# A change to a kernel

A Trainium2 kernel in raw Bass. Each change is traced through the code before it is run; then its result is given, and at the end why.

## The inputs

The reference program's inputs, by name, type and shape:

~~~text
x: float32 [8, 64, 256]
ctx_1024: float32 [8, 1601, 256]
fside_1xSxS2_0: float32 [1, 64, 1601]
L0_xattn_W1: float32 [256, 256]
L0_xattn_b1: float32 [256]
L0_xattn_W2: float32 [256, 256]
L0_xattn_b2: float32 [256]
L0_attn_Wq: float32 [256, 256]
L0_attn_Wk: float32 [256, 256]
L0_attn_Wv: float32 [256, 256]
L0_attn_Wb: float32 [16, 256]
L0_attn_Wo: float32 [256, 256]
L0_attn_conv_q: float32 [256, 4]
L0_attn_conv_k: float32 [256, 4]
L0_attn_conv_v: float32 [256, 4]
L0_attn_o_norm_w: float32 [16]
L0_ffn_gate_w: float32 [16, 256]
L0_ffn_expert_bias: float32 [16]
L0_ffn_w_gate: float32 [16, 256, 256]
L0_ffn_w_up: float32 [16, 256, 256]
L0_ffn_w_down: float32 [16, 256, 256]
L0_ffn_shared_gate_w: float32 [256, 256]
L0_ffn_shared_up_w: float32 [256, 256]
L0_ffn_shared_down_w: float32 [256, 256]
L1_xattn_w_sim: float32 [768]
L1_xattn_b_sim: float32 [1]
L1_xattn_W_qv: float32 [1024, 256]
L1_xattn_b_qv: float32 [256]
L1_attn_Wq: float32 [256, 256]
L1_attn_bq: float32 [256]
L1_attn_Wk: float32 [256, 256]
L1_attn_bk: float32 [256]
L1_attn_Wv: float32 [256, 256]
L1_attn_bv: float32 [256]
L1_attn_Wo: float32 [256, 256]
L1_attn_bo: float32 [256]
L1_ffn_Wr: float32 [8, 256]
L1_ffn_br: float32 [8]
L1_ffn_W1: float32 [8, 1024, 256]
L1_ffn_b1: float32 [8, 1024]
L1_ffn_W2: float32 [8, 256, 1024]
L1_ffn_b2: float32 [8, 256]
~~~

## The kernel

This version passes the check below. Parts that the changes do not touch are left out, as marked.

~~~python
from contextlib import ExitStack
import concourse.bass as bass
from concourse import mybir
F32 = mybir.dt.float32
F32R = mybir.dt.float32r
ALU = mybir.AluOpType
ACT = mybir.ActivationFunctionType
AX = mybir.AxisListType
P = 128
B, S, D = 8, 64, 256
T = B * S
NT = T // P
# ... lines 13 to 17 left out
H, HD = 16, 16
# ... lines 19 to 47 left out
def perceiver(nc, x_in, ctx_n, ctx_t, mask_in, w_small, cols_in, rows_in, narrow_in, wqv_in,
              w_ffn0, w_ffn1, b2_in, out, stages):
    with ExitStack() as ctx:
        def sb(name, shape):
            return ctx.enter_context(nc.sbuf_tensor(name, shape, F32))
        def sem(name):
            return ctx.enter_context(nc.semaphore(name))
        X = sb("X", [P, NT, D])
        XN = sb("XN", [P, NT, D])
        XT = sb("XT", [P, DC, T])
        W = sb("W", [P, 10, DC, D])
        cols = sb("cols", [P, XCOLS])
        rows = sb("rows", [P, NROWS])
        narrow = sb("narrow", [P, DC, NNARROW])
        b2e = sb("b2e", [E1, D])
        ident = sb("ident", [P, P])
        eps5 = sb("eps5", [P, 1])
        eps6 = sb("eps6", [P, 1])
        headmask = sb("headmask", [P, HC])
        index = sb("index", [P, NT, E1])
        further = ctx.enter_context(nc.sbuf_tensor("further", [1, OVER], mybir.dt.int32))
        stats = sb("stats", [P, NT, 6])
        mv = sb("mv", [P, NT, 2])
        std = sb("std", [P, NT])
        warm = sb("warm", [P, 1])
        big_at = -(-nc.sbuf_base // 32) * 32
        big = sb("big", [P, 14336])
        ctx_t_at = -(-nc.sbuf_base // 32) * 32
        CTX_T = sb("CTX_T", [P, 2, 2, DC, KEYS])
        ctx_n_at = -(-nc.sbuf_base // 32) * 32
        CTX_N = sb("CTX_N", [P, 2, 2, KT, D])
        ps = ctx.enter_context(nc.psum_tensor("ps", [P, 8, BANK], F32))
        psf = ps[:].rearrange("p b n -> p (b n)")
        scratch = nc.dram_tensor("scratch", [2, B, D, S], F32, kind="Internal").ap()
        scratch_beta = nc.dram_tensor("scratch_beta", [B, H, S], F32, kind="Internal").ap()
        def cut(at, *shape):
            n = 1
            for m in shape:
                n *= m
            v = big[:, at:at + n]
            if len(shape) == 2:
                v = v.rearrange("p (a b) -> p a b", a=shape[0])
            elif len(shape) == 3:
                v = v.rearrange("p (a b c) -> p a b c", a=shape[0], b=shape[1])
            return v
        def parts(name, at, *shape, room_at=big_at):
            n = 1
            for m in shape:
                n *= m
            t = nc.alloc_sbuf_tensor_at(name, [P, n], F32R, offset=room_at + 4 * at)
            if len(shape) == 1:
                return t[:]
            if len(shape) == 2:
                return t[:].rearrange("p (a b) -> p a b", a=shape[0])
            return t[:].rearrange("p (a b c) -> p a b c", a=shape[0], b=shape[1])
        maskP = cut(0, KEYS)
        prob = [cut(1601, KEYS), cut(3202, KEYS)]
        probT = [cut(4804, KT, P), cut(6468, KT, P)]
        QT = cut(8132, DC, T)
        W21, WFOLD = cut(9156, DC, D), cut(9668, DC, D)
        gcol, hcol, hscaled = cut(10180, DC), cut(10182, DC), cut(10440, DC)
        gwide = cut(10184, DC, P)
        F3, F4 = cut(9156, DC, T), cut(10180, DC, T)
        HQT = cut(11204, DC, T)
        crow = cut(12228, NT)
        mx = cut(12232, NT)
        nmx = cut(12236, NT)
        den = cut(12240, NT)
        rec = cut(12244, NT)
        batt = cut(12248, P)
        bsum = cut(12376, 2)
        bmask = cut(12378, NT, 2)
        hcb = cut(12386, DC, B)
        hq = cut(12402, D)
        battv = batt.rearrange("p (a b) -> p a b", a=2)
        Y = [[cut(1024 * z + 512 * m, B, S) for m in range(DC)] for z in range(3)]
        raw = [cut(3072 + 1024 * z, HD, S) for z in range(2)]
        KN = cut(5120, S + 2, HD)
# ... lines 126 to 132 stand in the diff
        state = [cut(9640 + 256 * r, HD, HD) for r in range(2)]
        terms = [cut(10152 + HD * TERMS * r, HD, TERMS) for r in range(2)]
        outer = [cut(10760 + 256 * r, HD, HD) for r in range(2)]
        uu = cut(11272, UNROLL, HD)
        qn, qscale, qs2, os = (cut(11528 + 64 * r, NT, H) for r in range(4))
        betaT = big[0:H, 11784:11784 + T]
        qsq = cut(11784, DC, T)
        QM = cut(12808, DC * HC // 2, P)
        AT = [cut(3072, H, S), cut(4096, H, S), cut(1024, H, S),
              XN[:].rearrange("p i c -> p (i c)").rearrange("p (h t) -> p h t", h=H)]
        UT = cut(11784, NT, D)
        ON1 = cut(5120, NT, D)
        OSQ = cut(7232, NT, D)
        OTr = cut(0, DC, T)
        causal = cut(13832, S)
        WG = [cut(1024 * r, 2, DC, D) for r in range(2)]
        WD = [cut(2048 + 512 * r, DC, D) for r in range(2)]
        WG_L = [parts(f"WG_L{r}", 1024 * r, 2, DC, D) for r in range(2)]
        WD_L = [parts(f"WD_L{r}", 2048 + 512 * r, DC, D) for r in range(2)]
        WG_H = [parts(f"WG_H{r}", 3072 + 1024 * r, 2, DC, D) for r in range(2)]
        WD_H = [parts(f"WD_H{r}", 5120 + 512 * r, DC, D) for r in range(2)]
        G = cut(6144, DC, T)
        sg, sel, rep = cut(7168, NT, E0), cut(7232, NT, E0), cut(7296, NT, E0)
        top8 = cut(7360, NT, 8)
        csum = cut(7392, NT)
        cw = cut(7396, NT, E0 + 1)
        HT_H = [parts(f"HT_H{r}", 7552 + 1024 * r, DC, T) for r in range(2)]
        HT_L = [parts(f"HT_L{r}", 9600 + 1024 * r, DC, T) for r in range(2)]
        XT_H, XT_L = parts("XT_H", 11648, DC, T), parts("XT_L", 12672, DC, T)
        KM = [cut(0, HC, T), cut(4096, HC, T)]
        QTT = cut(8192, DC, T)
        PA = [cut(9216, H, S), cut(10240, H, S)]
        PAT = [cut(11264, HC, P), cut(12288, HC, P)]
        ON = cut(13312, D)
        OAT = cut(13568, DC, P)
        am, asum = cut(13824, H), cut(13840, H)
        bkm = cut(13856, HC)
        XD = cut(11264, DC, B, 2 * S)
        VM = CTX_N[:].rearrange("p a b c k -> p (a b c k)")[:, 0:B * H * HD].rearrange(
            "p (b h m) -> p b h m", b=B, h=HC)
        HF = cut(0, FC, P)
        XG = cut(1024, DC, 2 * P)
        YB = [cut(1536, D), cut(1792, D)]
        HF_H, HF_L = parts("HF_H", 2048, FC, P), parts("HF_L", 3072, FC, P)
        PG = parts("PG", 6272, NT, 2 * P)
        XN_H, XN_L = parts("XN_H", 7296, NT, D), parts("XN_L", 8320, NT, D)
        PS = [parts(f"PS{r}", 9344 + 512 * r, T) for r in range(2)]
        YB_H = [parts(f"YB_H{r}", 10368 + 256 * r, D) for r in range(2)]
        YB_L = [parts(f"YB_L{r}", 10880 + 256 * r, D) for r in range(2)]
        lg, oh, eq = cut(4096, NT, E1), cut(4128, NT, E1), cut(4160, NT, E1)
        lmax, lmin = cut(4192, NT), cut(4196, NT)
        ohT = big[0:E1, 4200:4200 + T]
        posrow = cut(4736, T)
        diag = cut(5248, NT, P)
        rank, over = cut(5760, NT, E1), cut(5792, NT, E1)
        more, ostart, oend, shift = cut(5824, E1), cut(5832, E1), cut(5840, E1), cut(5848, E1)
        gt3 = cut(5856, E1, OVER)
        low_more = cut(5888, E1, E1)
        ended = cut(5952, OVER, E1)
        oexp = cut(5976, OVER)
        pos = cut(5984, NT)
        posm = cut(6144, NB + 1, NT)
        osel = cut(6000, OVER, E1)
        obias = cut(6024, FC, E1)
        ctx_nf = CTX_N[:].rearrange("p a b c k -> p (a b c k)")
        def room(at, *shape):
            n = 1
            for m in shape:
                n *= m
            v = ctx_nf[:, at:at + n]
            return v.rearrange("p (a b) -> p a b", a=shape[0]) if len(shape) == 2 else v
        before = room(2048, P)
        ones = room(2176, P)
        slots = room(2304, P)
        slotcol = room(2432, NB)
        first_slot = room(2624, NB + 1, NT)
        lower = room(2496, E1, E1)
        own_block = room(2560, E1)
        full = room(2568, E1, OVER)
        order = room(2592, OVER, E1)
        jump = room(2616, E1)
        ctx_tf = CTX_T[:].rearrange("p a b c k -> p (a b c k)")
        WE1 = [ctx_tf[:, at:at + 2048].rearrange("p (c n) -> p c n", c=DC) for at in (0, 8192)]
        WE2 = [ctx_tf[:, at:at + 2048].rearrange("p (c n) -> p c n", c=FC) for at in (2048, 10240)]
        WE2_H = [parts(f"WE2_H{r}", 4096 + 2048 * r, FC, D, room_at=ctx_n_at) for r in range(2)]
        WE2_L = [parts(f"WE2_L{r}", at, FC, D, room_at=ctx_t_at) for r, at in ((0, 2048), (1, 10240))]
        WQV = ctx_tf[:, 4096:6144].rearrange("p (c n) -> p c n", c=2 * NT)
        ld_x, ld_w, ld_mask, ld_rest = sem("ld_x"), sem("ld_w"), sem("ld_mask"), sem("ld_rest")
        ld_ct = [sem(f"ld_ct{r}") for r in range(2)]
        ld_cn = [sem(f"ld_cn{r}") for r in range(2)]
        ld_wg = [sem(f"ld_wg{r}") for r in range(2)]
        ld_wd = [sem(f"ld_wd{r}") for r in range(2)]
        ld_we = [sem(f"ld_we{r}") for r in range(2)]
        ld_we2 = [sem(f"ld_we2{r}") for r in range(2)]
        ld_wqv = sem("ld_wqv")
        consts = sem("consts")
        vec, sca, pol = sem("vec"), sem("sca"), sem("pol")
        ln_stat, ln_std, ln_xn, ln_tr, ln_xt = (sem(n) for n in ("ln_stat", "ln_std", "ln_xn", "ln_tr", "ln_xt"))
        pj_ready, pj_a, pj_v = sem("pj_ready"), sem("pj_a"), sem("pj_v")
        cr_ready, cr_taken = sem("cr_ready"), sem("cr_taken")
        sc_ready, sc_taken = sem("sc_ready"), sem("sc_taken")
        mx_ready, ex_ready, bt_ready = sem("mx_ready"), sem("ex_ready"), sem("bt_ready")
        pt_ready, pt_taken = sem("pt_ready"), sem("pt_taken")
        ld_early, filled, emptied_a, emptied_v = (sem(n) for n in ("ld_early", "filled", "emptied_a", "emptied_v"))
        pv_ready, pv_taken, on_ready, on_taken = (sem(n) for n in ("pv_ready", "pv_taken", "on_ready", "on_taken"))
        xa_done, third_ready = sem("xa_done"), sem("third_ready")
        small_pe, small_v, small_a = sem("small_pe"), sem("small_v"), sem("small_a")
        ap_ready, conv_done, silu_done = sem("ap_ready"), sem("conv_done"), sem("silu_done")
        first_tap = sem("first_tap")
        y_out = [sem(f"y_out{z}") for z in range(2)]
        y_in = [sem(f"y_in{z}") for z in range(2)]
        b_ready = sem("b_ready")
# ... lines 245 to 251 stand in the diff
        un_ready, ut_ready, ut_taken, o_half, o_ready, os_v, os_a, on1_ready, ot_ready, ot_taken = (
            sem(n) for n in ("un_ready", "ut_ready", "ut_taken", "o_half", "o_ready", "os_v", "os_a", "on1_ready", "ot_ready",
                             "ot_taken"))
        gt_ready, gt_act, route_done = sem("gt_ready"), sem("gt_act"), sem("route_done")
        gu_ready, silu0, h0_done, d_ready, y0_taken = (
            sem(n) for n in ("gu_ready", "silu0", "h0_done", "d_ready", "y0_taken"))
        x_high, x_low, wg_high, wg_low, wd_high, wd_low, h_high, h_low = (
            sem(n) for n in ("x_high", "x_low", "wg_high", "wg_low", "wd_high", "wd_low", "h_high", "h_low"))
        f_ready, relu_a, relu_v, y1_ready, y1_taken = (
            sem(n) for n in ("f_ready", "relu_a", "relu_v", "y1_ready", "y1_taken"))
        room_made, pg_ready, xg_ready, xg_taken, ps_ready, put_done, further_ready = (
            sem(n) for n in ("room_made", "pg_ready", "xg_ready", "xg_taken", "ps_ready", "put_done", "further_ready"))
        xn_high, xn_low, we_high, we_low, hf_high_a, hf_low, y1_high, y1_low = (
            sem(n) for n in ("xn_high", "xn_low", "we_high", "we_low", "hf_high_a", "hf_low", "y1_high", "y1_low"))
        qk_ready, q_taken, k_a, k_v = sem("qk_ready"), sem("q_taken"), sem("k_a"), sem("k_v")
        xd_ready, v_ready, v_taken = sem("xd_ready"), sem("v_ready"), sem("v_taken")
        as_ready, sub_done, pa_ready = sem("as_ready"), sem("sub_done"), sem("pa_ready")
        at_ready, at_a = sem("at_ready"), sem("at_a")
        ao_ready, aon_ready, aot_ready, aoc_ready, ay_ready, ay_taken = (
            sem(n) for n in ("ao_ready", "aon_ready", "aot_ready", "aoc_ready", "ay_ready", "ay_taken"))
        stored = sem("stored")
        block = ctx.enter_context(nc.Block())
        def w_of(n, c, m):
            return W[:, n, c, m * P:(m + 1) * P]
        def turned_context(engine, fills):
            for f in fills:
                if (f % 2 == 0) != (engine is nc.scalar):
                    continue
                engine.wait_ge(filled, f + 1)
                if f < CF - 1:
                    j, (half, c) = f // 4, divmod(f % 4, 2)
                    dst, src = CTX_T[:, 0, half, c, BANK * j:BANK * (j + 1)], ps[:, TURN_BANKS[f % 3]]
                else:
                    w = keys_of(KT - 1, P)
                    dst = CTX_T[:, 0].rearrange("p b c k -> p (b c) k")[:, :, KEYS - w:KEYS]
                    src = ps[:, TURN_BANKS[f % 3]].rearrange("p (a b) -> p a b", b=P)[:, :, 0:w]
                if engine is nc.scalar:
                    nc.scalar.activation(dst, src, ACT.Copy).then_inc(emptied_a, 1)
                else:
                    nc.vector.tensor_copy(dst, src).then_inc(emptied_v, 1)
        def column(at):
            return cols[:, at:at + 1] if isinstance(at, int) else cols[:, bass.ds(at, 1)]
        def bcast(v, shape):
            return v.rearrange("p (n o) -> p n o", o=1).to_broadcast(shape)
        def bcast_mid(v, shape):
            return v.rearrange("p (o n) -> p o n", o=1).to_broadcast(shape)
        @block.sync
        def _(sp):
            sp.dma_start(X[:], x_in).then_inc(ld_x, 16)
            sp.dma_start(W[:, 0:2], w_small[:, 0:2]).then_inc(ld_w, 16)
            sp.dma_start(cols[:, 0:NCOLS], cols_in).then_inc(ld_w, 16)
            sp.dma_start(CTX_N[:, 0, :, 0:EARLY], ctx_n[0, :, :, 0:EARLY]).then_inc(ld_early, 16)
            sp.dma_start(CTX_N[:, 0, :, EARLY:KT], ctx_n[0, :, :, EARLY:KT]).then_inc(ld_cn[0], 16)
            sp.dma_start(maskP, mask_in).then_inc(ld_mask, 16)
            sp.dma_start(CTX_T[:, 1], ctx_t[1]).then_inc(ld_ct[1], 16)
            sp.dma_start(CTX_N[:, 1], ctx_n[1]).then_inc(ld_cn[1], 16)
            def context_t(n):
                sp.wait_ge(sc_ready, KB4 * (n - 1))
                sp.dma_start(CTX_T[:, n % 2], ctx_t[PAIR[n]]).then_inc(ld_ct[n % 2], 16)
            def context_n(n):
                sp.wait_ge(pv_ready, n - 1)
                sp.dma_start(CTX_N[:, n % 2], ctx_n[PAIR[n]]).then_inc(ld_cn[n % 2], 16)
            for n in range(2, NT):
                context_t(n)
            for n in range(2, NT):
                context_n(n)
            sp.dma_start(rows[:], rows_in).then_inc(ld_rest, 16)
            sp.dma_start(W[:, 2:10], w_small[:, 2:10]).then_inc(ld_rest, 16)
            sp.dma_start(narrow[:], narrow_in).then_inc(ld_rest, 16)
            sp.dma_start(b2e[:], b2_in).then_inc(ld_rest, 16)
            if stages > 1:
                def out_of(z, m):
                    sp.wait_ge(silu_done, 2 * z + m + 1)
                    sp.dma_start(scratch[z, :, m * P:(m + 1) * P, :].rearrange("b c t -> c b t"),
                                 Y[z][m]).then_inc(y_out[z], 16)
                def back(z):
                    sp.wait_ge(y_out[z], 32)
# ... lines 329 to 336 stand in the diff
                sp.dma_start(scratch_beta.rearrange("b h t -> h b t"),
                             betaT.rearrange("h (b t) -> h b t", b=B)).then_inc(b_out, 16)
                sp.wait_ge(b_out, 16)
                sp.dma_start(beta, scratch_beta.rearrange("b h t -> (b h) t")).then_inc(b_in, 16)
            if stages > 2:
                sp.wait_ge(xa_done, 2)
                def weights0(e, r, src):
                    if not isinstance(e, int) or e > 1:
                        sp.wait_ge(gu_ready, 2 * e - 2)
                    sp.dma_start(WG[r], src[:, 0:2]).then_inc(ld_wg[r], 16)
                    if not isinstance(e, int) or e > 1:
                        sp.wait_ge(d_ready, 2 * e + 1)
                    sp.dma_start(WD[r], src[:, 2]).then_inc(ld_wd[r], 16)
                for r in range(2):
                    weights0(r, r, w_ffn0[r])
                with sp.Fori(1, E0 // 2) as g:
                    for r in range(2):
                        weights0(2 * g + r, r, w_ffn0[bass.ds(2 * g + r, 1)].rearrange("e p a b c -> p (e a) b c"))
                weights0(E0, 0, w_ffn0[E0])
            if stages > 3:
                sp.wait_ge(xa_done, 3)
                for n in range(NT + 2, 2 * NT):
                    context_t(n)
                for n in range(NT + 2, 2 * NT):
                    context_n(n)
                sp.wait_ge(sc_ready, KB4 * (2 * NT - 1))
                sp.dma_start(WQV, wqv_in).then_inc(ld_wqv, 16)
            if stages > 5:
                def first(b, src):
                    sp.dma_start(WE1[b % 2], src[:, 0:2048].rearrange("p (c n) -> p c n", c=DC)).then_inc(ld_we[b % 2], 16)
                def second(b, src):
                    sp.dma_start(WE2[b % 2], src[:, 2048:4096].rearrange("p (c n) -> p c n", c=FC)).then_inc(
                        ld_we2[b % 2], 16)
                for b in range(2):
                    sp.wait_ge(sc_ready, KB4 * (2 * NT - 1 + b))
                    first(b, w_ffn1[b])
                    second(b, w_ffn1[b])
                with sp.Fori(1, E1 // 2) as g:
                    for r in range(2):
                        src = w_ffn1[bass.ds(2 * g + r, 1)].rearrange("e p n -> p (e n)")
                        sp.wait_ge(f_ready, 8 * g + (4 * r - 4))
                        first(r, src)
                        sp.wait_ge(y1_ready, 2 * g + (r - 1))
                        second(r, src)
                sp.wait_ge(further_ready, 1)
                for b in range(E1, NB):
                    e = sp.value_load(further[:, b - E1:b - E1 + 1], min_val=0, max_val=E1 - 1)
                    src = w_ffn1[bass.ds(e, 1)].rearrange("e p n -> p (e n)")
                    sp.wait_ge(f_ready, 4 * (b - 1))
                    first(b, src)
                    sp.wait_ge(y1_ready, b - 1)
                    second(b, src)
            sp.wait_ge(xa_done, stages)
            sp.dma_start(out, X[:]).then_inc(stored, 16)
            sp.wait_ge(stored, 16)
        @block.gpsimd
        def _(pool):
            n = [0]
            def chain(ins):
                n[0] += 1
                ins.then_inc(pol, 1)
                pool.wait_ge(pol, n[0])
            pool.memset(eps5[:], 1e-5).then_inc(consts, 1)
            pool.memset(eps6[:], 1e-6).then_inc(consts, 1)
            chain(pool.memset(ident[:], 0.0))
            pool.affine_select(out=ident[:], in_=ident[:], compare_op=ALU.not_equal, fill=1.0, base=0,
                               pattern=[[-1, P]], channel_multiplier=1).then_inc(consts, 1)
            chain(pool.memset(headmask[:], 1.0))
            chain(pool.affine_select(out=headmask[:], in_=headmask[:], compare_op=ALU.is_ge, fill=0.0, base=0,
                                     pattern=[[-HD, HC]], channel_multiplier=1))
            pool.affine_select(out=headmask[:], in_=headmask[:], compare_op=ALU.is_ge, fill=0.0, base=HD - 1,
                               pattern=[[HD, HC]], channel_multiplier=-1).then_inc(consts, 1)
            pool.iota(index[:], pattern=[[0, NT], [1, E1]], base=-E1, channel_multiplier=0,
                      allow_small_or_imprecise_dtypes=True).then_inc(consts, 1)
            if stages > 1:
                chain(pool.memset(causal, 1.0))
                for half in range(2):
                    rows_of = causal[S * half:S * (half + 1)]
# ... lines 415 to 428 stand in the diff
                    for r in range(UNROLL):
                        t = UNROLL * g + r
                        u = uu[:, r]
                        one, two = terms[(r + 1) % 2], terms[r % 2]
                        pool.wait_ge(tok, (STEPS_V * UNROLL) * g + (STEPS_V * r + 4))
                        pool.tensor_tensor(one[:, :, HD + 1], u, nega1[:, bass.ds(t + 1, 1)].to_broadcast([P, HD]),
                                           ALU.mult).then_inc(tok_p, 1)
                        pool.tensor_tensor(outer[r % 2], bcast(u, [P, HD, HD]),
                                           KN[:, bass.ds(t, 1)].to_broadcast([P, HD, HD]), ALU.mult).then_inc(tok_p, 1)
                        pool.tensor_tensor(two[:, :, HD + 2], u, nega2[:, bass.ds(t + 2, 1)].to_broadcast([P, HD]),
                                           ALU.mult).then_inc(tok_p, 1)
                        pool.tensor_copy(two[:, :, HD], VB[:, bass.ds(t + 2, 1)].rearrange(
                            "p o m -> p (o m)")).then_inc(tok_p, 1)
            if stages > 2:
                def low_gate(e, r):
                    pool.wait_ge(wg_high, e + 1)
                    pool.tensor_tensor(WG_L[r], WG[r], WG_H[r].bitcast(F32), ALU.subtract).then_inc(wg_low, 1)
                def low_down(e, r):
                    pool.wait_ge(wd_high, e + 1)
                    pool.tensor_tensor(WD_L[r], WD[r], WD_H[r].bitcast(F32), ALU.subtract).then_inc(wd_low, 1)
                low_gate(0, 0)
                low_gate(1, 1)
                with pool.Fori(0, E0 // 2 - 1) as g:
                    for r in range(2):
                        low_down(2 * g + r, r)
                        low_gate(2 * g + (r + 2), r)
                low_down(E0 - 2, 0)
                low_gate(E0, 0)
                low_down(E0 - 1, 1)
                low_down(E0, 0)
            if stages > 4:
                pool.wait_ge(ln_xt, 10)
                for c in range(DC):
                    pool.tensor_copy(XD[:, c].rearrange("p b (o z) -> p b o z", o=2),
                                     XT[:, c].rearrange("p (b o z) -> p b o z", b=B, o=1).to_broadcast(
                                         [P, B, 2, S])).then_inc(xd_ready, 1)
            if stages > 5:
                def count(v, pattern, base=0, channel_multiplier=0):
                    pool.iota(v, pattern=pattern, base=base, channel_multiplier=channel_multiplier,
                              allow_small_or_imprecise_dtypes=True).then_inc(room_made, 1)
                chain(pool.memset(before, 1.0))
                pool.affine_select(out=before, in_=before, compare_op=ALU.is_gt, fill=0.0, base=0,
                                   pattern=[[1, P]], channel_multiplier=-1).then_inc(room_made, 1)
                chain(pool.memset(lower, 1.0))
                pool.affine_select(out=lower, in_=lower, compare_op=ALU.is_gt, fill=0.0, base=0,
                                   pattern=[[1, E1], [-1, E1]], channel_multiplier=0).then_inc(room_made, 1)
                pool.memset(ones, 1.0).then_inc(room_made, 1)
                count(slots, [[1, P]])
                count(slotcol, [[P, NB]], channel_multiplier=1)
                count(first_slot, [[P, NB + 1], [0, NT]])
                count(own_block, [[P, E1]])
                count(full, [[0, E1], [P, OVER]], base=P)
                count(order, [[1, OVER], [0, E1]])
                count(jump, [[-P, E1]], base=P * (E1 - 1))
                def low_part(b, r):
                    pool.wait_ge(we_high, b + 1)
                    pool.tensor_tensor(WE2_L[r], WE2[r], WE2_H[r].bitcast(F32), ALU.subtract).then_inc(we_low, 1)
                low_part(0, 0)
                with pool.Fori(0, NB // 2) as g:
                    for r in range(2):
                        low_part(2 * g + (r + 1), 1 - r)
        @block.scalar
        def _(act):
            n = [0]
            def chain(ins):
                n[0] += 1
                ins.then_inc(sca, 1)
                act.wait_ge(sca, n[0])
            act.wait_ge(consts, 2)
            def tables(func):
                act.activation(warm[:], eps5[:], func).then_inc(sca, 1)
# ... lines 500 to 559 left out
            if stages > 1:
# ... lines 561 to 581 left out
                act.activation(sq, raw[0], ACT.Square).then_inc(ksq_done, 1)
# ... lines 583 to 594 left out
                act.sem_inc(u_kept, 1)
# ... lines 596 to 743 left out
        def _(dve):
            n = [0]
            def chain(ins):
                n[0] += 1
                ins.then_inc(vec, 1)
                dve.wait_ge(vec, n[0])
# ... lines 750 to 755 left out
            def normalize(k):
                for i in range(NT):
                    dve.bn_stats(stats[:, i], X[:, i]).then_inc(vec, 1)
# ... lines 759 to 765 left out
                for i in range(NT):
                    dve.tensor_scalar(XN[:, i], X[:, i], mv[:, i, 0:1], std[:, i:i + 1], ALU.subtract,
# ... lines 768 to 772 left out
            def cross(s, row_weights=None):
                def scores(p):
# ... lines 775 to 791 left out
                    chain(dve.reduce_max(mx[:, i:i + 1], prob[p % 2], axis=AX.X))
                    dve.tensor_scalar(nmx[:, p:p + 1], mx[:, i:i + 1], -1.0, None, ALU.mult).then_inc(mx_ready, 1)
                def finish(p):
                    k = NT * s + p
                    i = PAIR[k]
                    dve.wait_ge(ex_ready, k + 1)
                    chain(dve.reciprocal(rec[:, p:p + 1], den[:, p:p + 1]))
                    dve.wait_ge(pv_ready, k + 1)
                    if s == 0:
                        dve.scalar_tensor_tensor(X[:, i], ps[:, 6, 0:D], rec[:, p:p + 1], X[:, i],
                                                 ALU.mult, ALU.add).then_inc(pv_taken, 1)
                    else:
                        if p:
                            dve.wait_ge(on_ready, p)
                        dve.tensor_scalar(hq, ps[:, 6, 0:D], rec[:, p:p + 1], None, ALU.mult).then_inc(pv_taken, 1)
                scores(0)
                for p in range(NT):
                    if p + 1 < NT:
                        scores(p + 1)
                    elif s:
                        row_weights()
                    finish(p)
                    if s and p:
                        third(p - 1)
                if s == 0:
                    dve.wait_ge(pv_taken, NT)
            dve.wait_ge(ld_x, 16)
            normalize(0)
            dve.wait_ge(ld_w, 32)
            dve.wait_ge(pj_ready, 1)
            dve.tensor_copy(W21[:, 1], ps[:, 1, 0:D]).then_inc(pj_v, 1)
            chain(dve.tensor_tensor(gcol, ps[:, 4, 0:DC], cols[:, C_B2:C_B2 + DC], ALU.add))
            for c in range(DC):
                chain(dve.tensor_copy(gwide[:, c], gcol[:, c:c + 1].to_broadcast([P, P])))
            dve.sem_inc(pj_v, 1)
            turned_norm(0)
            dve.wait_ge(pj_ready, 2)
            dve.tensor_copy(WFOLD[:, 1], ps[:, 3, 0:D]).then_inc(pj_v, 1)
            dve.wait_ge(pj_ready, 3)
            chain(dve.tensor_copy(hcol, ps[:, 5, 0:DC]))
            dve.tensor_scalar(hscaled, hcol, SCALE, None, ALU.mult).then_inc(pj_v, 1)
            dve.wait_ge(pj_ready, 5)
            dve.tensor_scalar(QT[:, 1], ps[:, 1], SCALE, hscaled[:, 1:2], ALU.mult, ALU.add).then_inc(pj_v, 1)
            dve.wait_ge(cr_ready, 1)
            chain(dve.tensor_scalar(crow, ps[:, 6, 0:NT], SCALE, None, ALU.mult))
            dve.wait_ge(ld_mask, 16)
            cross(0)
            dve.sem_inc(xa_done, 1)
            if stages > 1:
                norm(1)
                dve.wait_ge(ld_rest, 64)
                for k in range(6):
                    z, m = divmod(k, 2)
                    c = C_CONV + 8 * z + 4 * m
                    dve.wait_ge(first_tap, k + 1)
                    pre = ps[:, k].rearrange("p (b t) -> p b t", b=B)
                    for back in range(1, TAPS):
                        ins = dve.scalar_tensor_tensor(Y[z][m][:, :, back:S], pre[:, :, 0:S - back],
                                                       cols[:, c + TAPS - 1 - back:c + TAPS - back],
                                                       Y[z][m][:, :, back:S], ALU.mult, ALU.add)
                        if back < TAPS - 1:
                            chain(ins)
                        else:
                            ins.then_inc(conv_done, 1)
                dve.wait_ge(ksq_done, 1)
                dve.reduce_sum(ss, sq.rearrange("p d t -> p t d"), axis=AX.X).then_inc(dl_v, 1)
                for v in (KB, VB):
                    chain(dve.memset(v[:, S:S + 2], 0.0))
                for v in (nega1, nega2):
                    chain(dve.memset(v[:, S:S + 2], 0.0))
                for v in (state[0], outer[1], terms[1]):
                    dve.memset(v, 0.0).then_inc(tok, 1)
                dve.wait_ge(dl_a, 1)
                chain(dve.tensor_scalar(nk, nk, 1e-6, None, ALU.max))
# ... lines 866 to 881 stand in the diff
                dve.wait_ge(tok, 5)
                def recur(first, end):
                    with dve.Fori(first, end) as g:
                        for r in range(UNROLL):
                            t = UNROLL * g + r
                            base = (STEPS_V * UNROLL) * g + (STEPS_V * r + 5)
                            own = (STEPS_P * UNROLL) * g + (STEPS_P * r + 3)
                            dve.wait_ge(tok_p, own - 2)
                            dve.wait_ge(tok, base - 2)
                            dve.tensor_tensor(state[(r + 1) % 2], state[r % 2], outer[(r + 1) % 2],
                                              ALU.add).then_inc(tok, 1)
                            if r % (UNROLL // 2) == UNROLL // 2 - 1:
                                dve.wait_ge(u_kept, 2 * g + (2 if r == UNROLL - 1 else 1))
                            dve.wait_ge(tok_p, own + 1)
                            dve.wait_ge(tok, base)
                            dve.reduce_sum(uu[:, (r + 1) % UNROLL], terms[(r + 1) % 2], axis=AX.X).then_inc(tok, 1)
                            dve.wait_ge(tok, base + 1)
                            dve.tensor_tensor(terms[r % 2][:, :, 0:HD], state[(r + 1) % 2],
                                              KB[:, bass.ds(t + 2, 1)].to_broadcast([P, HD, HD]),
                                              ALU.mult).then_inc(tok, 1)
                def scale_u(part):
                    t = slice(S // 2 * part, S // 2 * (part + 1))
                    dve.wait_ge(u_kept, S // UNROLL * (part + 1) + 1)
                    dve.tensor_tensor(U[:, t], U[:, t], bcast(nk[:, t], [P, S // 2, HD]), ALU.mult).then_inc(un_ready, 1)
                def mask(part):
                    t = slice(S // 2 * part, S // 2 * (part + 1))
                    for i in range(NT):
                        dve.wait_ge(kq_taken, 4 * i + 4)
                        dve.tensor_tensor(AT[i][:, :, t], AT[i][:, :, t], bcast_mid(causal[:, t], [P, H, S // 2]),
                                          ALU.mult).then_inc(kq_masked, 1)
                recur(0, S // UNROLL // 2)
                scale_u(0)
                dve.wait_ge(causal_made, 2)
                mask(0)
                recur(S // UNROLL // 2, S // UNROLL)
                scale_u(1)
                dve.wait_ge(o_half, 1)
                mask(1)
                dve.wait_ge(tok_p, STEPS_P * S + 3)
                dve.wait_ge(q_norm, 1)
                chain(dve.tensor_scalar(qscale, qn, 1e-6, None, ALU.max))
                chain(dve.reciprocal(qscale, qscale))
                chain(dve.tensor_scalar(qscale, qscale, HD ** -0.5, None, ALU.mult))
                chain(dve.tensor_tensor(qs2, qscale, qscale, ALU.mult))
                def by_head(v, k):
                    return v[:, 2 * k:2 * k + 2].rearrange("p i (h m) -> p (i h) m", m=HD)
                def flat(v, k):
                    return v[:, 2 * k:2 * k + 2].rearrange("p i h -> p (i h)")
                for k in range(2):
                    dve.wait_ge(o_ready, k + 1)
                    raw_o = ps[:, 2 + k].rearrange("p (h m) -> p h m", m=HD)
                    chain(dve.tensor_copy(by_head(ON1, k), raw_o))
                    chain(dve.tensor_tensor(by_head(OSQ, k), by_head(ON1, k), by_head(ON1, k), ALU.mult))
                    chain(dve.reduce_sum(flat(os, k), by_head(OSQ, k), axis=AX.X))
                    dve.tensor_tensor(flat(os, k), flat(os, k), flat(qs2, k), ALU.mult).then_inc(os_v, 1)
                for k in range(2):
                    dve.wait_ge(os_a, k + 1)
                    chain(dve.reciprocal(flat(os, k), flat(os, k)))
                    chain(dve.tensor_tensor(flat(os, k), flat(os, k), flat(qscale, k), ALU.mult))
                    dve.tensor_tensor(by_head(ON1, k), by_head(ON1, k), bcast(flat(os, k), [P, 2 * H, HD]),
                                      ALU.mult).then_inc(on1_ready, 1)
                dve.wait_ge(ot_ready, 2)
                dve.tensor_scalar(OTr[:, 1], ps[:, 5], cols[:, C_ON:C_ON + 1], None, ALU.mult).then_inc(ot_taken, 1)
                for i in range(NT):
                    dve.wait_ge(ap_ready, 7 + i)
                    chain(dve.tensor_tensor(X[:, i], ps[:, i, 0:D], X[:, i], ALU.add))
                dve.sem_inc(xa_done, 1)
            if stages > 2:
                norm(2)
                dve.wait_ge(x_high, 1)
# ... lines 952 to 959 left out
                chain(dve.reduce_sum(csum, cw[:, :, 0:E0], axis=AX.X))
# ... lines 961 to 972 left out
                def weigh(e, two_e):
                    for i in range(NT):
# ... lines 975 to 977 left out
                        dve.scalar_tensor_tensor(X[:, i], ps[:, 4 + i // 2, D * (i % 2):D * (i % 2 + 1)], w, X[:, i],
                                                 ALU.mult, ALU.add).then_inc(y0_taken, 1)
                dve.sem_inc(h_low, 2)
                split(0, 0)
                dve.sem_inc(y0_taken, 1)
# ... lines 983 to 991 left out
                dve.sem_inc(xa_done, 1)
            if stages > 3:
# ... lines 994 to 1000 left out
                for i in range(NT):
                    chain(dve.tensor_tensor(X[:, i], X[:, i], rows[:, R_QV:R_QV + D], ALU.add))
                chain(dve.memset(bmask, 0.0))
                def row_weights():
                    dve.wait_ge(small_pe, 1)
                    pm = ps[0:NT, 0, 0:P].rearrange("p (a b) -> p a b", a=2)
                    chain(dve.reduce_max(bsum[0:NT], pm, axis=AX.X))
                    dve.tensor_tensor(battv[0:NT], pm, bcast(bsum[0:NT], [NT, 2, S]), ALU.subtract).then_inc(small_v, 1)
                    dve.wait_ge(small_a, 2)
                    chain(dve.reduce_sum(bsum[0:NT], battv[0:NT], axis=AX.X))
# ... lines 1011 to 1025 left out
                for i in range(NT):
                    dve.wait_ge(small_pe, 4 + i)
                    chain(dve.tensor_tensor(X[:, i], ps[:, 3 + i, 0:D], X[:, i], ALU.add))
                dve.sem_inc(xa_done, 1)
            if stages > 4:
                norm(4)
                chain(dve.tensor_scalar(bkm, headmask[:], cols[:, C_BK:C_BK + 1], None, ALU.mult))
                dve.sem_inc(small_v, 1)
                for i in range(NT):
                    chain(dve.tensor_tensor(X[:, i], X[:, i], rows[:, R_BO:R_BO + D], ALU.add))
# ... lines 1036 to 1047 left out
                def scaled(i):
                    dve.wait_ge(as_ready, i + 1)
                    sc = psf[:, 0:H * S].rearrange("p (h z) -> p h z", h=H)
                    chain(dve.reduce_max(am, sc, axis=AX.X))
                    dve.tensor_tensor(PA[i % 2], sc, bcast(am, [P, H, S]), ALU.subtract).then_inc(sub_done, 1)
                def weighted(i):
                    if i:
                        dve.wait_ge(aon_ready, i)
                    chain(dve.reduce_sum(asum, PA[i % 2], axis=AX.X))
# ... lines 1057 to 1063 left out
                def add(i):
                    dve.wait_ge(ay_ready, i + 1)
                    dve.tensor_tensor(X[:, i], ps[:, 6, 0:D], X[:, i], ALU.add).then_inc(ay_taken, 1)
# ... lines 1067 to 1076 left out
                dve.sem_inc(xa_done, 1)
            if stages > 5:
# ... lines 1079 to 1082 left out
                chain(dve.reduce_max(lmax, lg, axis=AX.X))
                chain(dve.tensor_tensor(eq, lg, bcast(lmax, [P, NT, E1]), ALU.is_equal))
                chain(dve.tensor_tensor(eq, eq, index[:], ALU.mult))
                chain(dve.tensor_reduce(lmin, eq, op=ALU.min, axis=AX.X))
                chain(dve.tensor_tensor(oh, index[:], bcast(lmin, [P, NT, E1]), ALU.is_equal))
                dve.sem_inc(route_done, 1)
# ... lines 1089 to 1095 left out
                chain(dve.reduce_sum(more, gt3, axis=AX.X))
                chain(dve.tensor_tensor(low_more, bcast_mid(more, [P, E1, E1]), lower, ALU.mult))
                chain(dve.reduce_sum(ostart, low_more, axis=AX.X))
# ... lines 1099 to 1107 left out
                chain(dve.reduce_sum(pos, rank, axis=AX.X))
# ... lines 1109 to 1118 left out
                dve.sem_inc(route_done, 1)
                dve.wait_ge(gt_ready, 4)
                chain(dve.tensor_copy(ohT, ps[0:E1, 5]))
                dve.sem_inc(route_done, 1)
                chain(dve.tensor_tensor(ended, bcast_mid(oend, [P, OVER, E1]), order, ALU.is_le))
                chain(dve.reduce_sum(oexp, ended, axis=AX.X))
# ... lines 1125 to 1159 left out
                for j in range(OVER):
# ... lines 1161 to 1163 left out
                    chain(dve.reduce_sum(cols[:, at:at + FC], obias, axis=AX.X))
                dve.sem_inc(ps_ready, 1)
# ... lines 1166 to 1171 left out
                for i in range(0, NT, 2):
                    chain(dve.tensor_tensor(X[:, i:i + 2].rearrange("p a b -> p (a b)"), ps[:, 6 + i // 2],
                                            X[:, i:i + 2].rearrange("p a b -> p (a b)"), ALU.add))
                dve.sem_inc(xa_done, 1)
        @block.tensor
        def _(pe):
# ... lines 1178 to 1390 left out
            if stages > 2:
# ... lines 1392 to 1395 left out
                pe.sem_inc(d_ready, 3)
# ... lines 1397 to 1602 left out
def kernel(x, ctx_1024, fside_1xSxS2_0, L0_xattn_W1, L0_xattn_b1, L0_xattn_W2, L0_xattn_b2, L0_attn_Wq, L0_attn_Wk,
# ... lines 1604 to 1624 left out
    arrays = {
# ... lines 1626 to 1628 left out
        "mask": np.concatenate([a(fside_1xSxS2_0)[0]] * 2, axis=0),
        "w_small": np.stack([chunked(w) for w in (
            turned(L0_xattn_W2), L0_xattn_W1,
            turned(L0_attn_Wk), turned(L0_attn_Wv), turned(L0_attn_Wq), turned(L0_attn_Wo),
            turned(L1_attn_Wq), turned(L1_attn_Wk), turned(L1_attn_Wv), turned(L1_attn_Wo))], axis=1),
        "cols": np.concatenate([
            columns(L0_xattn_b1), columns(L0_xattn_b2), taps(L0_attn_conv_k), taps(L0_attn_conv_v), taps(L0_attn_conv_q),
            np.tile(a(L0_attn_o_norm_w), HC).reshape(P, 1), np.zeros((P, 1), np.float32), columns(L1_xattn_w_sim),
            columns(L1_attn_bq), columns(L1_attn_bk), columns(a(L1_ffn_b1).reshape(-1))], axis=1),
        "rows": np.concatenate([spread(v) for v in (
            L1_xattn_b_qv, L1_attn_bv, L1_attn_bo, L0_ffn_expert_bias, L1_ffn_br, L1_xattn_b_sim)], axis=1),
        "narrow": np.concatenate([chunked(turned(w)) for w in (L0_attn_Wb, L0_ffn_gate_w, L1_ffn_Wr)], axis=2),
        "wqv": chunked(L1_xattn_W_qv),
        "w_ffn0": np.stack([
            chunked(turned(np.concatenate([a(w), a(shared)[None]], axis=0)))
            for w, shared in ((L0_ffn_w_gate, L0_ffn_shared_gate_w), (L0_ffn_w_up, L0_ffn_shared_up_w),
                              (L0_ffn_w_down, L0_ffn_shared_down_w))], axis=2),
        "w_ffn1": np.concatenate([
            chunked(turned(L1_ffn_W1)).reshape(E1, P, DC * F1), chunked(turned(L1_ffn_W2)).reshape(E1, P, FC * D)], axis=2),
# ... lines 1648 to 1656 left out
~~~

## The check

Each version is built for the chip and then run in the instruction-level simulator with its race detector on. The run must end, and the outputs must be finite and agree with the reference within bounds. A version can fail by a data race, a semaphore race, a deadlock, NaN or inf, wrong values, a read of memory that it has not written, or a refusal by the build. The simulator fills memory that was never written with NaN and refuses most reads of bytes that still belong to an earlier tile. The race detector takes semaphore waits and drains, with what follows from them, as order. Queue order serves between TensorE's matmuls and transposes, except in the row-tile case below; on another engine it does not order a compute instruction's write after an earlier compute instruction's read, whatever the distance. It also counts as data races, when nothing orders them, two engines on one PSUM bank and 32-partition quadrant, reads included; two matmuls from different row tiles of one tiling mode into one bank and quadrant; and two Pool instructions in which different Q7 cores both read or both write the same 16 partitions, the cores being counted from each operand's start partition. A wait on an engine's compute instruction covers its earlier compute instructions. Most reads of SBUF or PSUM bytes last written under another tensor's name are refused, padding included.

## Change 1, to the kernel above

~~~diff
--- before.py
+++ after.py
@@ -126,7 +126,7 @@
         KB = cut(6176, S + 2, HD)
         VB = cut(7232, S + 2, HD)
         sq = cut(8288, HD, S)
-        dot2 = cut(4096, S, HD)
+        dot2 = cut(12808, S, HD)
         U = cut(8288, S, HD)
         beta, ss, nk = cut(9312, S), cut(9376, S), cut(9440, S)
         nega1, nega2 = cut(9504, S + 2), cut(9572, S + 2)
@@ -245,7 +245,7 @@
         b_out, b_in = sem("b_out"), sem("b_in")
         q_sq, q_sum, q_norm = sem("q_sq"), sem("q_sum"), sem("q_norm")
         dl_v, dl_a = sem("dl_v"), sem("dl_a")
-        ksq_done, kb_done, vb_done, dot2_done = (sem(n) for n in ("ksq_done", "kb_done", "vb_done", "dot2_done"))
+        ksq_done, kn_done, vb_done, dot2_done = (sem(n) for n in ("ksq_done", "kn_done", "vb_done", "dot2_done"))
         tok, tok_p, u_kept = sem("tok"), sem("tok_p"), sem("u_kept")
         causal_made, qm_ready, kq_ready, kq_taken, kq_masked = (
             sem(n) for n in ("causal_made", "qm_ready", "kq_ready", "kq_taken", "kq_masked"))
@@ -329,8 +329,8 @@
                     sp.dma_start(raw[z], scratch[z].rearrange("b (h d) t -> (b h) d t", d=HD)).then_inc(y_in[z], 16)
                 out_of(0, 0)
                 out_of(0, 1)
+                back(0)
                 out_of(1, 0)
-                back(0)
                 out_of(1, 1)
                 back(1)
                 sp.wait_ge(small_a, 1)
@@ -415,14 +415,14 @@
                     pool.affine_select(out=rows_of, in_=rows_of, compare_op=ALU.is_ge, fill=0.0, base=0,
                                        pattern=[[1, S]], channel_multiplier=-1).then_inc(causal_made, 1)
                 pool.wait_ge(causal_made, 2)
+                pool.wait_ge(kn_done, 1)
+                pool.tensor_tensor(dot2[:, 0:S - 2], KN[:, 2:S], KN[:, 0:S - 2], ALU.mult).then_inc(dot2_done, 1)
                 pool.wait_ge(y_in[1], 16)
                 pool.wait_ge(b_in, 16)
+                pool.wait_ge(dot2_done, 1)
                 pool.tensor_tensor(VB[:, 0:S].rearrange("p t m -> p m t"), raw[1], bcast_mid(beta, [P, HD, S]),
                                    ALU.mult).then_inc(vb_done, 1)
                 pool.wait_ge(vb_done, 1)
-                pool.wait_ge(kb_done, 1)
-                pool.tensor_tensor(dot2[:, 0:S - 2], KB[:, 2:S], KN[:, 0:S - 2], ALU.mult).then_inc(dot2_done, 1)
-                pool.wait_ge(dot2_done, 1)
                 pool.wait_ge(tok, 5)
                 pool.sem_inc(tok_p, 3)
                 with pool.Fori(0, S // UNROLL) as g:
@@ -866,16 +866,19 @@
                 chain(dve.reciprocal(nk, nk))
                 chain(dve.tensor_tensor(KN[:, 0:S].rearrange("p t d -> p d t"), raw[0],
                                         bcast_mid(nk, [P, HD, S]), ALU.mult))
+                dve.sem_inc(kn_done, 1)
+                sqt = sq.rearrange("p d t -> p (d t)").rearrange("p (t d) -> p t d", d=HD)
+                chain(dve.tensor_tensor(sqt[:, 0:S - 1], KN[:, 1:S], KN[:, 0:S - 1], ALU.mult))
+                chain(dve.reduce_sum(nega1[:, 1:S], sqt[:, 0:S - 1], axis=AX.X))
                 dve.wait_ge(b_in, 16)
                 chain(dve.scalar_tensor_tensor(KB[:, 0:S], KN[:, 0:S], -1.0, bcast(beta, [P, S, HD]),
                                                ALU.mult, ALU.mult))
-                dve.sem_inc(kb_done, 1)
-                sqt = sq.rearrange("p d t -> p (d t)").rearrange("p (t d) -> p t d", d=HD)
-                chain(dve.tensor_tensor(sqt[:, 0:S - 1], KB[:, 1:S], KN[:, 0:S - 1], ALU.mult))
-                chain(dve.reduce_sum(nega1[:, 1:S], sqt[:, 0:S - 1], axis=AX.X))
-                dve.wait_ge(vb_done, 1)
                 dve.wait_ge(dot2_done, 1)
                 chain(dve.reduce_sum(nega2[:, 2:S], dot2[:, 0:S - 2], axis=AX.X))
+                for back, dots in ((1, nega1), (2, nega2)):
+                    chain(dve.scalar_tensor_tensor(dots[:, back:S], dots[:, back:S], -1.0, beta[:, back:S],
+                                                   ALU.mult, ALU.mult))
+                dve.wait_ge(vb_done, 1)
                 dve.wait_ge(tok, 3)
                 dve.tensor_copy(terms[1][:, :, HD], VB[:, 1]).then_inc(tok, 1)
                 dve.tensor_copy(uu[:, 0], VB[:, 0]).then_inc(tok, 1)
~~~

### Trace

Step 1. Hunks in order.
- `dot2` moves from `cut(4096, S, HD)` to `cut(12808, S, HD)`, which is columns 12808..13832 of `big`.
- Semaphore `kb_done` is renamed `kn_done`.
- SP: `back(0)` now comes before `out_of(1, 0)`. This touches `y_out[0]`, `y_in[0]`, `raw[0]` and `scratch[0]`.
- Pool: the `dot2` product now reads KN twice, waits on `kn_done`, and runs before the `y_in[1]` and `b_in` waits. The self-wait on `dot2_done` sits before the VB product.
- DVE: `kn_done` is raised after KN. The dot products use KN and KN, go to `nega1` and `nega2`, and are then scaled by -beta. The wait on `vb_done` moves later.

Step 2. Extents in `big`. S=64 and HD=16 give 1024 columns for each `[S, HD]` cut.
- `raw[0]` is 3072..4096 and `raw[1]` is 4096..5120.
- KN has 66*16=1056 columns, so it is 5120..6176. KB is 6176..7232 and VB is 7232..8288.
- `sq` and U are 8288..9312, beta is 9312..9376, ss is 9376..9440 and nk is 9440..9504.
- `nega1` is 9504..9570 and `nega2` is 9572..9638.
- state, terms, outer and uu begin at 9640 and end by 11528. The q columns end at 11784.
- `betaT` is 11784..12296 and `qsq` is 11784..12808.
- The new `dot2` is 12808..13832, and `causal` starts at 13832. So `dot2` touches neither neighbour.
- QM is `cut(12808, 8, P)`, exactly the same columns as `dot2`. Step 8 follows that overlap.

Step 3. Does the old place have to be left? Pool now writes `dot2` before it has read `raw[1]` for VB. At 4096 it would have overwritten the V data, or raced with the DMA into `raw[1]`. At 12808 it does neither, so the move and the reorder belong together.

Step 4. SP order. `back(0)` waits `y_out[0]` >= 32. Both `out_of(0, 0)` and `out_of(0, 1)` have been issued by then, giving 16+16. The two scratch writes have therefore landed before the read of `scratch[0]`, as the Trainium skill's page on DMA asks: a dependent DMA must wait for the full increment.
The destination 3072..4096 lies above Y[2], which ends at 3072, so no conv output shares its bytes. The new order drops the waits for `silu_done` >= 3 ahead of this DMA. What did they protect? Earlier use of these columns was `prob` in the cross attention. DVE adds the last context result only after `pv_ready`, raises `xa_done`, and runs `norm(1)` before the conv accumulations. A silu of z=0 follows those, so `silu_done` >= 2 already stands behind that stage.
`out_of(1, 0)` is issued later but waits on nothing that needs it. `silu_done` comes from conv work that does not read `raw[0]` in any printed line. ACT's Square of `raw[0]` uses `y_in[0]`, which now comes sooner. No cycle appears.

Step 5. Pool's new product. DVE writes `KN[:, 0:S]` through `chain`, which waits on its own completion, then executes `dve.sem_inc(kn_done, 1)`. The data are complete when the count reaches 1. Pool waits for that and reads KN rows 2..63 and 0..61, all inside the written 0..63. The output is `dot2[:, 0:62]`, and the DVE reduction reads the same 62 rows, so no unwritten row is touched. Operands are fp32 SBUF on Pool, all starting at partition 0, so the Q7 cores keep their own partitions.
Then `pool.wait_ge(dot2_done, 1)` holds before VB. VB reads `raw[1]` after `y_in[1]` and beta after `b_in`. Its output `VB[:, 0:S]` is disjoint from DVE's memset of rows S..S+1.

Step 6. Can Pool and DVE block one another? DVE raises `kn_done` without needing Pool. Pool raises `dot2_done` without `b_in` or `y_in[1]`. DVE waits `b_in`, writes KB, waits `dot2_done`, then later `vb_done`. Pool raises `vb_done` after two DMAs. The beta DMA depends on `small_a` and `b_out`, not on these two queues' new waits. `tok` still gets 3 from the memsets and 2 from the copies, so Pool's `tok` >= 5 passes. It then adds 3 to `tok_p`; the loop constants own=3 at r=0 and base=5 are unchanged. Neither `kn_done` nor `dot2_done` has another producer, so no wait is ambiguous.

Step 7. Values and DVE hazards. `sqt` overwrites `sq`. The prior reader is `reduce_sum(ss, ...)`, which raises `dl_v`. Since then DVE has waited on `dl_a` and on several chained instructions, and a wait on an engine's compute instruction covers its earlier compute instructions.
Row i of `sqt` is KN[i+1]*KN[i], for i=0..62, and lands in `nega1[1..63]`. The middle value is `nega1[32]`=KN[32]·KN[31], then times -1 and beta[32]. The old form was KB[32]·KN[31] with KB=-beta*KN, the same apart from rounding.
For `nega2`, row 0 gives KN[2]·KN[0] into index 2, scaled by `beta[:, 2]`. Row 61 gives index 63, scaled by beta[63]. Both scalings are chained in place with equal step-1 shapes and lengths 63 and 62. The zeros at 64 and 65 stay. Pool reads t+1 from 1 to 64 and t+2 from 2 to 65, all written. Its reads follow `tok` >= 9 at t=0, which follows the scalings. beta is read after `b_in` >= 16.
The later `vb_done` wait still precedes `VB[:, 1]` and `VB[:, 0]`, its first DVE readers.

Step 8. The shared bytes of QM. No printed Pool, SP or DVE line writes QM, and TensorE cannot write SBUF, so by elimination its writer is in the left-out ACT lines. The product's last reader is `reduce_sum(nega2[:, 2:S], ...)`, completed before `tok` reaches 4. If every QM write follows an ACT wait on recurrence `tok`, it is ordered. If ACT builds the first masked queries straight after its silu work, it races.
U at `cut(8288, ...)` aliases `sq`, so ACT's copies into U must follow the setup. AT[1] at 4096 was likewise the old `dot2`, so its writer had to follow the `nega2` reduction. These show ACT does wait past the setup for related work, but do not place the first QM write. The deciding lines are left out.

Step 9. Does moving `dot2` weaken AT[1]? Its bytes are now last read by Pool's VB product. DVE waits `vb_done` before the `tok` copies, so anything ordered after `tok` 4 remains ordered after that read.

Step 10. Weighing. Every printed order, value and extent closes. The riskiest new access is Pool's write of 12808..13832 over QM's columns. On the printed side it is closed by `dve.wait_ge(dot2_done, 1)` with the chained reduction ahead of the `tok` copies; the QM writer's own wait is unseen. Forecast: a pass, with a data race on QM as the chief alternative.

Verdict before the run: it passes the check (chance of passing: 64 in 100).

### Result

The version passed the check.

## Why change 1 passed

A near version failed with a data race:

~~~text
RaceCondition: Single-core race (core 0)
WRITE(big) without proper synchronization with prior op READ(big) that updates b_out to 16, but this WRITE only waited on b_out >= 0. The prior op is SDMA packets on HWDGE queue of SP (qSPDynamicHW) engines 0,1,2,3,4,5,6,7,8,9,10,11,12,13,14,15 (#22 on engine 0).
Prior Instruction I-114 :  SP DMACopy wait:S[small_a]>=1 out=[dt.float32@scratch_beta_set:[[64, 16], [1024, 8], [1, 64]]] in=[dt.float32@big_set+11784:[[14336, 16], [64, 8], [1, 64]]] queue=qSPDynamicHW mode=Copy oob_is_err=True cce_op=AluOpType.bypass single_packet=False ant_dge_precooked=True  update:S[b_out]+=16
[cut]
~~~

From that version to this one:

~~~diff
--- before.py
+++ after.py
@@ -127,5 +127,5 @@
         VB = cut(7232, S + 2, HD)
         sq = cut(8288, HD, S)
-        dot2 = cut(11784, S, HD)
+        dot2 = cut(12808, S, HD)
         U = cut(8288, S, HD)
         beta, ss, nk = cut(9312, S), cut(9376, S), cut(9440, S)
~~~

The easiest break was the new early write. The Pool product into `dot2` used to follow `pool.wait_ge(b_in, 16)`. It now follows only `causal_made` and `kn_done`, so nothing orders it after SP's store of `betaT`, which is not known complete until `b_out` reaches 16. SP itself waits for that count before loading beta and raising `b_in`.

The near version had `dot2 = cut(11784, S, HD)`, columns 11784..12808, over `betaT` at 11784..12296. Its message names the SP DMACopy reading `big` at 11784, updating `b_out` to 16, and a WRITE that "only waited on b_out >= 0". The message does not print the writer, but the Pool product is the likely one, since the two versions differ only in the place of `dot2`.

The line `dot2 = cut(12808, S, HD)` covers 12808..13832: it begins where `qsq` ends and stops where `causal` starts, clear of `betaT`. The overlap that remains within this stage is QM. The product's last read, the chained `nega2` reduction, completes before `tok` reaches 4. The QM writer is left out; the pass shows it was ordered in the simulator.

The deciding rule comes from the check and the message: a compute instruction's write needs a wait that covers an earlier SP DMA's read of the same bytes. Between such a write and such a read, disjoint bytes need none.

The trace in hindsight. The forecast was right. Step 2 decided it through its extents: `betaT` ends at 12296 and the new `dot2` begins at 12808. The trace never said that the early Pool write now outruns the `betaT` store, so the main risk was closed by place alone. Step 10 named QM instead, which was a real open point.

Step 7 is false in "Its reads follow `tok` >= 9 at t=0". With g=0 and r=0 the Pool wait is for 4, after the earlier wait for 5. The order still holds, because the scalings finish before the copy that raises `tok` to 4.

Step 8 rested on left-out ACT lines, and step 4 on the left-out `silu_done` producer. The pass settles both in the simulator; a chip was not run.

To carry over. When a product is moved ahead of a DMA wait, list every buffer that shares its output's bytes, and check for a DMA still reading them whose completion that wait used to imply.
